# A change to a kernel

A Trainium2 kernel in raw Bass. Each change is traced through the code before it is run; then its result is given, and at the end why.

## The inputs

From the reference program:

~~~python
kernel_name = 'mk_decoder_preln_d1_seqx_r2_e878f8'
~~~

The reference program's inputs, by name, type and shape:

~~~text
x: float32 [16, 224, 512]
ctx_768: float32 [16, 750, 384]
mask_BxS2_bf1: bool [16, 750]
L0_attn_W_in: float32 [3072, 512]
L0_attn_b_in: float32 [3072]
L0_attn_W_out: float32 [512, 1024]
L0_attn_b_out: float32 [512]
L0_xattn_Wq: float32 [512, 512]
L0_xattn_Wk: float32 [384, 512]
L0_xattn_Wv: float32 [384, 512]
L0_xattn_Wo: float32 [512, 512]
L0_ffn_router_w: float32 [8, 512]
L0_ffn_wg: float32 [8, 512, 2048]
L0_ffn_wu: float32 [8, 512, 2048]
L0_ffn_wd: float32 [8, 2048, 512]
~~~

## The kernel

This version passes the check below. Parts that the changes do not touch are left out, as marked.

~~~python
import concourse.bass as bass
from concourse import mybir
from contextlib import ExitStack
import numpy as np
F32 = mybir.dt.float32
F32R = mybir.dt.float32r
I32 = mybir.dt.int32
U32 = mybir.dt.uint32
ALU = mybir.AluOpType
ACT = mybir.ActivationFunctionType
AX = mybir.AxisListType
B, T, D = 16, 224, 512
N = B * T
P = 128
HT = T // 2
KD = D // P
EPS = 1e-5
SH, SD = 16, 64
SG = SH // 4
SV = SH * SD
# ... lines 21 to 32 left out
class Opening:
    def __init__(self, c, nc):
# ... lines 35 to 46 left out
        self.q_st = place("q_st", W, [P, XH, T], F32R)
# ... lines 48 to 63 left out
        self.ident = c.enter_context(nc.sbuf_tensor("ident", [P, P], F32))
        def sem(name):
            return c.enter_context(nc.semaphore(name))
# ... lines 67 to 71 left out
def self_attention(nc, x, ctx, cmask, w_in, b_in, w_out, b_out, w_q, w_k, w_v, router_w, cst, x1, x1n, obias, op):
    with ExitStack() as outer:
        def sb(stack, name, shape, dt=F32):
            return stack.enter_context(nc.sbuf_tensor(name, shape, dt))
        def sem(name):
            return outer.enter_context(nc.semaphore(name))
        ident, win_hi, win_lo = op.ident, op.win_hi, op.win_lo
        wout_hi = sb(outer, "wout_hi", [P, SV // P, D], F32R)
        wout_lo = sb(outer, "wout_lo", [P, SV // P, D], F32R)
        bias = sb(outer, "bias", [P, 24])
# ... lines 82 to 233 left out
        with ExitStack() as c:
# ... lines 235 to 242 left out
            mx = [sb(c, f"mx{i}", [HT, 2, 2]) for i in range(2)]
# ... lines 244 to 246 left out
            pj = c.enter_context(nc.psum_tensor("pj", [P, 512], F32))
            pv = [c.enter_context(nc.psum_tensor(f"pv{i}", [P, 512], F32)) for i in range(2)]
            psS = [c.enter_context(nc.psum_tensor(f"psS{i}", [P, 512], F32)) for i in range(2)]
            psT = [c.enter_context(nc.psum_tensor(f"psT{i}", [P, 512], F32)) for i in range(2)]
            psY = c.enter_context(nc.psum_tensor("psY", [P, 512], F32))
            xres_loaded, xres_ready, stored = sem("xres_loaded"), sem("xres_ready"), op.stored
            qk_full, qk_out, turned, rope, qk_ready = (sem(n) for n in ("qk_full", "qk_out", "turned", "rope", "qk_ready"))
            s_full, s_taken, p_ready, recip, pn_ready = (sem(n) for n in ("s_full", "s_taken", "p_ready", "recip", "pn_ready"))
            t_full, pt_ready, y_full, y_high, y_ready = (sem(n) for n in ("t_full", "pt_ready", "y_full", "y_high", "y_ready"))
            v_full, v_out, o_full, o_ready = (sem(n) for n in ("v_full", "v_out", "o_full", "o_ready"))
            normed, n_stored = sem("normed"), op.n_stored
            swapped = [sem(f"swapped{i}") for i in range(4)]
# ... lines 259 to 270 left out
            with nc.Block() as block:
                @block.sync
                def _(sp):
# ... lines 274 to 297 left out
                    def open_cross():
# ... lines 299 to 301 left out
                        sp.dma_start(op.mk8[:], cmask[0:1, :].to_broadcast((P, S2))).then_inc(op.m_loaded, 16)
                        sp.dma_start(op.rw[:], router_w).then_inc(op.rw_loaded, 16)
                        sp.dma_start(op.ctxt[:], ctx.rearrange("b (k p) d -> b p k d", p=KR)[0]).then_inc(op.c_loaded, 16)
# ... lines 305 to 330 left out
                def _(pe):
# ... lines 332 to 343 left out
                    def project_v(part, h, o):
                        rows, cols = slice(h * HT, (h + 1) * HT), slice(2 * SV + part * 512, 2 * SV + part * 512 + 512)
# ... lines 346 to 349 left out
                    def project_out(part, h, o):
                        rows = slice(h * HT, (h + 1) * HT)
# ... lines 352 to 356 left out
                    def scores(t, par):
                        pe.wait_ge(qk_ready, t + 1)
                        if not below(t, 1):
                            pe.wait_ge(s_taken, 2 * t)
                        hi, lo = qk_hi[par], qk_lo[par]
                        for h in range(2):
                            n, q, to = HT * (h + 1), slice(h * HT, h * HT + HT), h * HT
                            for a, b_ in ((hi, hi), (hi, lo), (lo, hi)):
                                for hd in range(2):
                                    rows = slice(hd * SD, hd * SD + SD)
# ... lines 367 to 459 left out
                def _(act):
                    def out_x(b, h, o):
                        act.wait_ge(x_turned, 2 * b + h + 1)
                        act.activation(xT_hi[:, :, h * HT:(h + 1) * HT],
                                       o[:, 0:KD * HT].rearrange("p (k c) -> p k c", k=KD), ACT.Copy).then_inc(x_high, 1)
                    def out_qk(t, u):
# ... lines 466 to 468 left out
                        for s in range(2):
                            act.activation(qk[u % 4][:, s, :], pj[:, s * T:(s + 1) * T], ACT.Identity,
                                           bias=bias[:, s * 8 + u:s * 8 + u + 1]).then_inc(qk_out, 1)
                    def out_v(n, part, h):
                        act.wait_ge(v_full, n + 1)
                        act.activation(v[:, h, part * 512:part * 512 + 512], pv[h][0:HT, :], ACT.Copy).then_inc(v_out, 1)
                    def exps(t, par):
                        for hd in range(2):
                            act.wait_ge(s_taken, 2 * t + hd + 1)
                            act.activation(pr[par][:, hd, 0:HT], pr[par][:, hd, 0:HT], ACT.Exp, bias=mx[par][:, hd, 0:1], scale=-1.0,
                                           accum_out=sums[par][:, hd, 0:1])
                            act.activation(pr[par][:, hd, HT:3 * HT], pr[par][:, hd, HT:3 * HT], ACT.Exp, bias=mx[par][:, hd, 1:2],
                                           scale=-1.0, accum_out=sums[par][:, hd, 1:2]).then_inc(p_ready, 1)
                    def out_p(t, par):
                        if not below(t, 2):
                            act.wait_ge(y_full, t - 1)
                        for hd in range(2):
                            act.wait_ge(t_full, 2 * t + hd + 1)
                            act.activation(pt[par][:, hd, :], psT[hd][0:HT, 0:3 * HT], ACT.Copy).then_inc(pt_ready, 1)
                    def high_y(t, u):
                        act.wait_ge(y_full, t + 1)
                        act.activation(yT_hi[:, u, :], psY[:, 0:T], ACT.Copy).then_inc(y_high, 1)
# ... lines 491 to 494 left out
                    def batch(b, first, last):
                        t = PAIRS * b
                        for u in range(PAIRS):
# ... lines 498 to 510 left out
                            if u == 4 and not last:
                                out_x(b + 1, 0, pv[0])
                                out_x(b + 1, 1, pj)
                            if u >= 6 and last:
                                high_w(u - 6)
                    def high_w(i):
                        act.wait_ge(op.w_loaded[i], 16)
                        act.activation((op.wq, op.wk, op.wv)[i][0][:], op.raws[i][:], ACT.Copy).then_inc(op.w_hi, 1)
# ... lines 519 to 524 left out
                def _(pool):
                    pool.wait_ge(const_loaded, 48)
                    def turn_at(t, u, n):
                        i = u % 4
                        pool.wait_ge(swapped[i], 64 * n + 64)
                        pool.tensor_tensor(qks[i][:], qks[i][:], cos[:].unsqueeze(1).to_broadcast((P, 2, T)), ALU.mult)
                        pool.tensor_tensor(qk[i][:], qk[i][:], ssin[:].unsqueeze(1).to_broadcast((P, 2, T)), ALU.mult).then_inc(turned, 1)
                    def add_bias(b):
                        pool.wait_ge(xres_loaded, 16 * b + 16)
                        pool.tensor_tensor(xres[:], xres[:], obias[:].unsqueeze(1).to_broadcast((HT, 2, D)), ALU.add).then_inc(xres_ready, 1)
# ... lines 535 to 546 left out
                    pool.memset(op.q_st[96:99, :, :].bitcast(F32), 1.0).then_inc(xres_ready, 1)
                    pool.wait_ge(xres_ready, B + 1)
                @block.vector
                def _(dve):
# ... lines 551 to 562 left out
                    def rotate(t, u):
                        i, par = u % 4, u % 2
                        dve.wait_ge(turned, t + 1)
                        dve.tensor_tensor(qk[i][:], qk[i][:], qks[i][:], ALU.add).then_inc(rope, 1)
# ... lines 567 to 572 left out
                    def mask_max(t, par):
# ... lines 574 to 577 left out
                        for hd in range(2):
                            for h in range(2):
                                n, to = HT * (h + 1), h * HT
                                m = dve.tensor_tensor_reduce(pr[par][:, hd, to:to + n], psS[hd][0:HT, to:to + n], mask[:, h, 0:n],
                                                             -SD ** -0.5, -NEG, ALU.add, ALU.min, mx[par][:, hd, h:h + 1])
                            m.then_inc(s_taken, 1)
# ... lines 584 to 594 left out
                    def residual(b, h):
                        dve.wait_ge(xres_ready, b + 1)
                        dve.wait_ge(o_full, 2 * b + h + 1)
                        dve.tensor_tensor(xres[:, h, :], pv[h][0:HT, :], xres[:, h, :], ALU.add).then_inc(o_ready, 1)
                    rotate(0, 0)
                    def batch(b, first, last):
                        t = PAIRS * b
                        for u in range(PAIRS):
# ... lines 603 to 617 left out
                            if u == 4 and not last:
                                low_x(b + 1, 0, pv[0])
                                low_x(b + 1, 1, pj)
# ... lines 621 to 649 left out
S2, C = 750, 384
KB = 6
KR = S2 // KB
CD = C // P
XH, XD = 16, 32
HALF = S2 // 2
KHALF = (slice(0, 374), slice(374, 750))
# ... lines 657 to 667 left out
BANKS = 3
class Bank:
    def __init__(self, at, b, per_batch):
        self.bank = at % BANKS
        self.n = at + b * per_batch
        self.before = at // BANKS + b * (per_batch // BANKS)
        self.after = self.before + 1
# ... lines 675 to 687 left out
def split_no(b, name):
    def among(names):
        return [n for n in names if n[0] in "XCQK"]
    if isinstance(b, int) and b == -1:
        return among(U_PRE).index(name)
    start = len(among(U_PRE))
    if isinstance(b, int) and b == B - 1:
# ... lines 695 to 700 stand in the diff
    with ExitStack() as outer:
        def sb(stack, name, shape, dt=F32):
            return stack.enter_context(nc.sbuf_tensor(name, shape, dt))
        def sem(name):
            return outer.enter_context(nc.semaphore(name))
        wq, wk, wv, wo, ident, rw = op.wq, op.wk, op.wv, op.wo, op.ident, op.rw
        rwT = sb(outer, "rwT", [P, KD, E])
        with ExitStack() as c:
            xt, xres, ctxt, q_st, mk8 = op.xt, op.xres, op.ctxt, op.q_st, op.mk8
            xT = [sb(c, f"x_xT{i}", [P, KD, T], F32R) for i in range(2)]
            cT = [sb(c, f"cT{i}", [P, CD, S2], F32R) for i in range(2)]
            qT = [sb(c, f"qT{i}", [P, KD, T], F32R) for i in range(2)]
            kT = [[sb(c, f"kT{p}{i}", [P, S2], F32R) for i in range(2)] for p in range(2)]
            k_st = [sb(c, f"k_st{i}", [P, S2], F32R) for i in range(8)]
            v = sb(c, "x_v", [KR, KB, D])
# ... lines 716 to 723 stand in the diff
            xr = sb(c, "x_xr", [HT, 2, D])
            xrT = [sb(c, "x_xrT0", [P, KD, HT]), op.xrT1]
            stats, mv, lnw = sb(c, "x_stats", [HT, 2, 6]), sb(c, "x_mv", [HT, 2, 2]), sb(c, "x_lnw", [HT, 8])
            pj = [c.enter_context(nc.psum_tensor(f"x_pj{i}", [P, 512], F32)) for i in range(BANKS)]
            psS = c.enter_context(nc.psum_tensor("x_psS", [P, 2, 512], F32))
            psE = [c.enter_context(nc.psum_tensor(f"x_psE{i}", [P, 512], F32)) for i in range(2)]
            psYZ = c.enter_context(nc.psum_tensor("x_psYZ", [P, 512], F32))
            psY, psZ = psYZ[:, 0:T], psYZ[:, T:2 * T]
            gate, filled, zeroed, stored, rw_turned, rw_out, wo_loaded = (
                sem("x_" + n) for n in ("gate", "filled", "zeroed", "stored", "rw_turned", "rw_out", "wo_loaded"))
# ... lines 734 to 739 stand in the diff
            newton = sem("x_newton")
            last_sum, last_out, last_added = (sem("x_" + n) for n in ("last_sum", "last_out", "last_added"))
            last_norm = sem("x_last_norm")
            pj_free = [sem(f"x_pj_free{i}") for i in range(BANKS)]
            k_placed = [sem(f"k_placed{j}") for j in range(4)]
            q_placed = [sem(f"q_placed{j}") for j in range(2)]
# ... lines 746 to 749 left out
            cv = ctx.rearrange("b (k p) d -> b p k d", p=KR)
# ... lines 751 to 764 left out
            with nc.Block() as block:
                @block.sync
                def _(sp):
                    def load_x(b, turned=None):
                        if turned is not None:
                            hold(sp, gate, pj_full, turned.n + 1)
                        sp.dma_start(xt[:], at(nv, b, "o p h d -> (o p) h d")).then_inc(x_loaded, 16)
                    def load_ctx(b):
# ... lines 773 to 775 left out
                        sp.dma_start(mk8[:], cmask[b:b + 1, :].to_broadcast((P, S2)) if isinstance(b, int)
                                     else cmask[bass.ds(b, 1), :].to_broadcast((P, S2))).then_inc(m_loaded, 16)
# ... lines 778 to 782 left out
                    def store(b, u):
                        hold(sp, gate, pj_free[u.bank], u.after)
# ... lines 785 to 788 left out
                    def place_k(t, b, g, units):
                        for u in units:
                            hold(sp, gate, pj_free[u.bank], u.after)
                        if g == 0:
                            hold(sp, gate, mask_step, 3 * b + 3)
                        if below(t, 1):
                            sp.wait_ge(zeroed, 1)
                        for j in range(4):
# ... lines 797 to 800 left out
                            slot, src = k_st[4 * (g % 2) + j], kT[g % 2]
                            rows = slice(32 * j, 32 * j + 32)
                            sp.dma_start(slot[0:32, :].bitcast(F32), src[0][rows, :].bitcast(F32)).then_inc(k_placed[j], 16)
                            sp.dma_start(slot[32:64, :].bitcast(F32), src[1][rows, :].bitcast(F32)).then_inc(k_placed[j], 16)
                            sp.dma_start(slot[64:96, :].bitcast(F32), src[0][rows, :].bitcast(F32)).then_inc(k_placed[j], 16)
                            if g < 2:
                                sp.dma_start(slot[96:97, :].bitcast(F32), mk[96:97, :]).then_inc(k_placed[j], 16)
                    def place_q(b, half, units):
                        for u in units:
                            hold(sp, gate, pj_free[u.bank], u.after)
                        if not below(b, 1):
                            hold(sp, gate, st_full, 48 * b - 24 + 24 * half)
                        for j in range(4):
                            rows = slice(32 * j, 32 * j + 32)
                            for s, p in enumerate((0, 0, 1)):
                                sp.dma_start(q_st[32 * s:32 * s + 32, 8 * half + j:8 * half + 8:4, :].bitcast(F32),
                                             qT[p][rows, 2 * half:2 * half + 2, :].bitcast(F32)).then_inc(q_placed[half], 16)
# ... lines 818 to 851 left out
                    sp.dma_start(ov[B - 1], xres[:]).then_inc(stored, 16)
                    sp.wait_ge(xr_ready, 2 * B - 1)
                    sp.wait_ge(last_norm, 1)
                    sp.dma_start(rv[B - 1], xr[:]).then_inc(xr_stored, 16)
                    hold(sp, gate, stored, 16 * B)
# ... lines 857 to 867 stand in the diff
                            n, out = 4 * t + j, ptsum[4 * (g % 2) + j]
                            pool.wait_ge(exp_done, 3 * n + 3)
                            pool.tensor_tensor(part[:], pt[j][:, 0, :], pt[j][:, 1, :], ALU.add).then_inc(parted, 1)
                            pool.wait_ge(parted, 2 * n + 1)
                            pool.tensor_tensor(part[:], part[:], pt[j][:, 2, :], ALU.add).then_inc(parted, 1)
# ... lines 873 to 875 left out
                            pool.tensor_tensor(out[:], part[:, 0:T], part[:, T:2 * T], ALU.add).then_inc(pt_summed, 1)
                            pool.wait_ge(pt_summed, n + 1)
                    def root(b, i):
# ... lines 879 to 886 left out
                        pool.tensor_scalar(a, a, -0.5, 1.5, ALU.mult, ALU.add).then_inc(newton, 1)
# ... lines 888 to 904 left out
                def _(pe):
                    def bank(u):
                        if not (isinstance(u.before, int) and u.before == 0):
                            pe.wait_ge(pj_free[u.bank], u.before)
                        return pj[u.bank]
                    def done(u):
                        pe.wait_ge(pj_free[u.bank], u.after)
                    def turn_x(u, b, h):
                        pe.wait_ge(x_loaded, 16 * b + 16)
                        o = bank(u)
                        for k in range(KD):
                            m = pe.transpose(o[:, k * HT:(k + 1) * HT], xt[:, h, k * P:(k + 1) * P], ident[0:HT, 0:HT])
                        m.then_inc(pj_full, 1)
                    def turn_ctx(u, b, k, s):
                        pe.wait_ge(c_loaded, 16 * b + 16)
                        o = bank(u)
                        for i in range(3):
                            m = pe.transpose(o[:, i * KR:(i + 1) * KR], ctxt[:, 3 * s + i, k * P:(k + 1) * P], ident[0:KR, 0:KR])
                        m.then_inc(pj_full, 1)
                    def project_q(u, i, *x_units):
# ... lines 925 to 930 left out
                        m.then_inc(pj_full, 1)
                    def project_k(u, g, s, *c_units):
                        for x in c_units:
                            done(x)
                        o, cols, rows = bank(u), slice(g * P, (g + 1) * P), KHALF[s]
                        for k in range(CD):
                            m = mm3(pe, o[:, 0:rows.stop - rows.start], (wk[0][:, k, cols], wk[1][:, k, cols]),
                                    (cT[0][:, k, rows], cT[1][:, k, rows]), k == 0, k == CD - 1)
                        m.then_inc(pj_full, 1)
                    def project_v(u, half, r):
                        o, rows, cols = bank(u), slice(r * KR, (r + 1) * KR), slice(half * 256, half * 256 + 256)
                        for k in range(CD):
                            m = mm3(pe, o[0:KR, 0:256], (cT[0][:, k, rows], cT[1][:, k, rows]), (wv[0][:, k, cols], wv[1][:, k, cols]),
                                    k == 0, k == CD - 1)
                        m.then_inc(pj_full, 1)
                    def project_out(u, b, h):
# ... lines 947 to 950 left out
                        m.then_inc(pj_full, 1)
                    def turn_rows(u, b, h, wait=True):
# ... lines 953 to 955 left out
                        for k in range(KD):
                            m = pe.transpose(o[:, k * HT:(k + 1) * HT], xr[:, h, k * P:(k + 1) * P], ident[0:HT, 0:HT])
                        m.then_inc(pj_full, 1)
                    def route(u, *n_units):
                        for x in n_units:
                            done(x)
                        o = bank(u)
                        for h in range(2):
                            for k in range(KD):
# ... lines 965 to 976 stand in the diff
                            pe.wait_ge(s_taken, n)
                        for s in range(2):
                            m = pe.matmul(psS[0:HT, s, 0:376], q_st[0:97, head, h * HT:(h + 1) * HT],
                                          k_st[4 * (g % 2) + j][0:97, SHALF[s]], start=True, stop=True)
                        m.then_inc(s_full, 1)
                    def shifted(t, g, j, units):
                        for i in units:
                            n = 12 * t + 3 * j + i
                            if not below(n, 2):
                                pe.wait_ge(exp_done, n - 1)
# ... lines 987 to 994 stand in the diff
                        if not below(t, 1):
                            pe.wait_ge(y_ready, t)
                        for r in range(KB):
                            for j in range(4):
                                head = 4 * g + j
                                m = pe.matmul(psY[32 * j:32 * j + 32, 0:T], v[:, r, head * XD:(head + 1) * XD],
                                              pt[j][:, r // 2, (r % 2) * T:(r % 2 + 1) * T], start=(r == 0), stop=(r == KB - 1))
                        m.then_inc(y_full, 1)
                    def totals(t, g):
# ... lines 1004 to 1008 left out
                        for j in range(4):
                            m = pe.matmul(psZ[32 * j:32 * j + 32, 0:T], ones[:], ptsum[4 * (g % 2) + j][:], start=True, stop=True)
                        m.then_inc(z_full, 1)
                    pe.wait_ge(op.rw_loaded, 16)
                    for k in range(KD):
                        m = pe.transpose(psYZ[:, k * E:(k + 1) * E], rw[:, k * P:(k + 1) * P], ident[0:E, 0:E])
# ... lines 1015 to 1027 left out
                    pe.wait_ge(zeroed, 1)
# ... lines 1029 to 1130 left out
                    def last_project(h, k):
                        m = pe.matmul(psS[0:HT, h, :], yT[:, k, h * HT:(h + 1) * HT], wo[:, k, :], start=(k == 0), stop=(k == KD - 1))
# ... lines 1133 to 1161 left out
                def _(act):
                    def full(u):
                        act.wait_ge(pj_full, u.n + 1)
                        return pj[u.bank]
                    def high_x(u, h):
                        o = full(u)
                        act.activation(xT[0][:, :, h * HT:(h + 1) * HT], o[:, 0:4 * HT].rearrange("p (k t) -> p k t", k=KD),
                                       ACT.Copy).then_inc(hi_done, 1)
                    def high_ctx(u, k, s):
                        o = full(u)
                        act.activation(cT[0][:, k, s * HALF:(s + 1) * HALF], o[:, 0:HALF], ACT.Copy).then_inc(hi_done, 1)
                    def high_q(u, b, i):
# ... lines 1174 to 1177 left out
                        o = full(u)
                        act.activation(qT[0][:, i, :], o[:, 0:T], ACT.Copy, scale=valid[:, 0:1]).then_inc(hi_done, 1)
                    def high_k(u, b, g, s):
                        if s == 0 and not below(4 * b + g, 2):
                            for j in range(4):
                                act.wait_ge(k_placed[j], placed(b, g - 2) if g > 1 else placed(b - 1, g + 2))
                        o, cols = full(u), KHALF[s]
                        act.activation(kT[g % 2][0][:, cols], o[:, 0:cols.stop - cols.start], ACT.Copy).then_inc(hi_done, 1)
# ... lines 1186 to 1196 stand in the diff
                                for j in range(4):
                                    act.wait_ge(k_placed[j], placed(b - 1, 1))
                            act.wait_ge(m_loaded, 16 * b + 16)
                            act.activation(mk[:], mk8[:], ACT.Copy).then_inc(mask_step, 1)
                        elif i == 1:
                            act.wait_ge(valid_done, b + 1)
                            act.wait_ge(mask_step, 3 * b + 1)
                            act.activation(mk[96:97, :], mk[96:97, :], ACT.Copy, scale=BIG, bias=-BIG).then_inc(mask_step, 1)
                        else:
                            act.wait_ge(mask_step, 3 * b + 2)
                            act.activation(mk[96:97, :], mk[96:97, :], ACT.Copy, scale=valid[96:97, :]).then_inc(mask_step, 1)
                    def normalise(b, halves=range(2)):
# ... lines 1209 to 1214 left out
                        for h in halves:
                            act.activation(xr[:, h, :], xres[:, h, :], ACT.Identity, bias=lnw[:, 6 + h:7 + h],
                                           scale=lnw[:, 2 + h:3 + h]).then_inc(xr_ready, 1)
                    def out_rows(u, h):
                        o = full(u)
                        act.activation(xrT[h][:], o[:, 0:4 * HT].rearrange("p (k t) -> p k t", k=KD), ACT.Copy).then_inc(pj_free[u.bank], 1)
                    def out_logits(u, b):
                        o = full(u)
                        dst = logits[:, 2 * b:2 * b + 2, :] if isinstance(b, int) else logits[:, bass.ds(2 * b, 2), :]
                        act.activation(dst, o[0:HT, 0:2 * E].rearrange("p (h e) -> p h e", h=2), ACT.Copy).then_inc(pj_free[u.bank], 1)
                    def exps(t, j, units):
# ... lines 1226 to 1228 left out
                        for i in units:
                            act.wait_ge(st_full, 3 * n + i + 1)
                            act.activation(pt[j][:, i, :], psE[(j + i) % 2][0:KR, 0:2 * T], ACT.Exp,
                                           scale=XD ** -0.5).then_inc(exp_done, 1)
# ... lines 1233 to 1235 left out
                    act.activation(rwT[:], psYZ[:, 0:KD * E].rearrange("p (k e) -> p k e", k=KD), ACT.Copy).then_inc(rw_out, 1)
# ... lines 1237 to 1249 left out
                    def body(b, first, last):
# ... lines 1251 to 1324 left out
                                elif g == 2 and not last:
                                    high_q(U("Q1"), b + 1, 1)
                                    high_ctx(U("C11"), 1, 1)
                        for g in range(4):
                            n, prev = t + g, not (first and g == 0)
# ... lines 1330 to 1341 stand in the diff
                        exps(n - 1, j, range(3))
                    for h in range(2):
                        out_rows(unit_of(B - 1, f"N{h}_14"), h)
                    out_logits(unit_of(B - 1, "L_14"), B - 2)
                    normalise(B - 1, [0])
# ... lines 1347 to 1349 left out
                def _(dve):
                    def any_key(b):
                        dve.wait_ge(mask_step, 3 * b + 1)
                        dve.tensor_reduce(valid[:], mk[:], AX.X, ALU.max).then_inc(valid_done, 1)
                    def hi_ready(b, name):
                        dve.wait_ge(hi_done, split_no(b, name) + 1)
                    def low_x(b, h):
# ... lines 1357 to 1359 left out
                        dve.tensor_tensor(xT[1][:, :, cols], pj[u.bank][:, 0:4 * HT].rearrange("p (k t) -> p k t", k=KD),
                                          xT[0][:, :, cols].bitcast(F32), ALU.subtract).then_inc(pj_free[u.bank], 1)
                    def low_ctx(b, k, s):
# ... lines 1363 to 1365 left out
                        dve.tensor_tensor(cT[1][:, k, cols], pj[u.bank][:, 0:HALF], cT[0][:, k, cols].bitcast(F32),
                                          ALU.subtract).then_inc(pj_free[u.bank], 1)
                    def low_q(b, i):
                        u = unit_of(b, f"Q{i}")
                        hi_ready(b, f"Q{i}")
                        dve.scalar_tensor_tensor(qT[1][:, i, :], pj[u.bank][:, 0:T], valid[:, 0:1], qT[0][:, i, :].bitcast(F32),
                                                 ALU.mult, ALU.subtract).then_inc(pj_free[u.bank], 1)
                    def low_k(b, g, s):
                        u, cols = unit_of(b, f"K{g}{s}"), KHALF[s]
                        hi_ready(b, f"K{g}{s}")
                        dve.tensor_tensor(kT[g % 2][1][:, cols], pj[u.bank][:, 0:cols.stop - cols.start],
# ... lines 1377 to 1388 stand in the diff
                        dve.reciprocal(rz[:, cols], psZ[:, cols]).then_inc(recip, 1)
                    def out_y(t, g, out=None):
                        dve.wait_ge(recip, 2 * t + 2)
                        if out is not None:
                            dve.wait_ge(pj_full, out.n + 1)
                        dve.tensor_tensor(yT[:, g, :], psY, rz[:], ALU.mult).then_inc(y_ready, 1)
                    def residual(u, b, h):
                        dve.wait_ge(xres_loaded, 16 * b + 16)
                        dve.wait_ge(pj_full, u.n + 1)
                        dve.tensor_tensor(xres[:, h, :], pj[u.bank][0:HT, :], xres[:, h, :], ALU.add).then_inc(pj_free[u.bank], 1)
                    def router_norm(b, part, units=None):
                        k = RLN_STEPS * b + (10 if isinstance(b, int) and b == B - 1 else 0)
                        a, y, w, shift = (lnw[:, 2 * i:2 * i + 2] for i in range(4))
                        if part == 0:
                            for h in range(2):
                                if units is None:
                                    dve.wait_ge(last_added, h + 1)
                                else:
                                    hold(dve, gate, pj_free[units[h].bank], units[h].after)
                                dve.bn_stats(stats[:, h, :], xres[:, h, :]).then_inc(rln, 1)
                        elif part == 1:
                            hold(dve, gate, rln, k + 2)
                            for h in range(2):
                                dve.bn_aggr(mv[:, h, :], stats[:, h:h + 1, :]).then_inc(rln, 1)
                            dve.wait_ge(rln, k + 4)
                            dve.tensor_scalar(w, mv[:, :, 1], EPS, None, ALU.add).then_inc(rln, 1)
                        elif part == 2:
                            dve.wait_ge(rln, k + 5)
# ... lines 1417 to 1422 stand in the diff
                    for s in range(2):
                        for k in range(CD):
                            low_ctx(-1, k, s)
                    for i in range(2):
                        low_q(-1, i)
# ... lines 1428 to 1500 left out
                    def root(n):
                        a, y, w, shift = (lnw[:, 2 * i:2 * i + 2] for i in range(4))
                        for i in range(3):
# ... lines 1504 to 1508 left out
                            dve.scalar_tensor_tensor(y, a, 1.5, y, ALU.add, ALU.mult).then_inc(rln, 1)
# ... lines 1510 to 1512 left out
                    def normalise(b, halves, count):
                        dve.wait_ge(xr_stored, 16 * b)
                        for h in halves:
                            dve.tensor_scalar(xr[:, h, :], xres[:, h, :], lnw[:, 2 + h:3 + h], lnw[:, 6 + h:7 + h], ALU.mult,
                                              ALU.add).then_inc(count, 1)
# ... lines 1518 to 1525 left out
                    dve.tensor_reduce(ptsum[7][:], pt[3][:].rearrange("p a (s t) -> p t (a s)", s=2), AX.X, ALU.add).then_inc(last_sum, 1)
# ... lines 1527 to 1530 left out
                    for h in range(2):
                        dve.wait_ge(last_out, h + 1)
                        dve.tensor_tensor(xres[:, h, :], psS[0:HT, h, :], xres[:, h, :], ALU.add).then_inc(last_added, 1)
# ... lines 1534 to 1539 left out
                    dve.wait_ge(pj_full, u.n + 1)
                    dve.tensor_copy(xrT[1][:], pj[u.bank][:, 0:4 * HT].rearrange("p (k t) -> p k t", k=KD)).then_inc(pj_free[u.bank], 1)
# ... lines 1542 to 1544 left out
SLOT_TILES = -(-CAP // P)
# ... lines 1546 to 1549 left out
NT = N // HT
# ... lines 1551 to 1577 left out
def experts(nc, out, w_g, w_u, w_d, cst, rows_w, logits):
    with ExitStack() as c:
        def sb(name, shape, dt=F32):
            return c.enter_context(nc.sbuf_tensor(name, shape, dt))
        def sem(name):
            return c.enter_context(nc.semaphore(name))
        def psum(name):
            return c.enter_context(nc.psum_tensor(name, [P, 512], F32))
        consts = sb("r_consts", [P, C_END - 1024])
        ident = sb("r_ident", [P, P])
# ... lines 1588 to 1591 left out
        prob, rest, pick, weight = (sb("g_" + n, [HT, NT, E]) for n in ("prob", "rest", "pick", "weight"))
# ... lines 1593 to 1601 left out
        value = sb("value", [HT, 2, P, 2, SLOT_TILES], BF16)
# ... lines 1603 to 1620 left out
        load = {m: [sem(f"load_{m}{i}") for i in range(2)] for m in "gud"}
        names = ("gate", "gu_hi", "gu_lo", "d_hi", "d_lo", "up", "silu", "mul", "h_hi", "h_lo", "d_used", "y_full", "y_out",
                 "x_up", "x_hi", "x_lo", "wcol", "gidx", "xg", "cur", "scat", "sidx")
        S = {n: sem("e_" + n) for n in names}
        first_rows = [sem(f"first_rows{t}") for t in range(SLOT_TILES)]
        names = ("c_loaded", "step", "shifted", "exped", "sorted", "w_ready", "w_stored", "w_turned", "counted", "summed", "totals",
                 "carried", "placed", "pos_turned", "one_ready", "one_used", "tabled", "same_ready")
        c_loaded, step, shifted, exped, sorted_, w_ready, w_stored, w_turned, counted, summed, totals, carried, placed, pos_turned, \
            one_ready, one_used, tabled, same_ready = (sem("g_" + n) for n in names)
# ... lines 1630 to 1645 left out
        with nc.Block() as block:
            @block.sync
            def _(sp):
                def sl(view, e, dims):
                    return view[e] if isinstance(e, int) else view[bass.ds(e, 1)].rearrange(dims)
                def fetch_up(e, f, i, first):
                    n = FT * e + f
                    cols = slice(f * P, f * P + P) if isinstance(f, int) else bass.ds(f * P, P)
                    for k, (m, src, dst) in enumerate((("g", w_g, raw_g), ("u", w_u, raw_u))):
# ... lines 1655 to 1680 left out
                sp.dma_start(ident[:], cst[:, 0:P]).then_inc(c_loaded, 16)
# ... lines 1682 to 1699 left out
            def _(pool):
# ... lines 1701 to 1716 left out
                def expert(e, last):
                    pool.wait_ge(tabled, 2 * e + 2 if below(e, 2) else 6)
                    pool.tensor_copy(sidx[:], rows_of(scatter_rows, e)).then_inc(S["sidx"], 1)
                    for t in range(SLOT_TILES):
                        rows, k, cols, end = rows_now(t)
# ... lines 1722 to 1738 left out
                    for t in range(SLOT_TILES):
                        hold(pool, S["gate"], S["y_out"], SLOT_TILES * e + t + 1)
                        rows, _, cols, end = rows_now(t)
# ... lines 1742 to 1750 left out
            def _(pe):
# ... lines 1752 to 1840 left out
                def expert(e, j, last):
# ... lines 1842 to 1848 left out
                    def step(m, i, f):
# ... lines 1850 to 1868 left out
            def _(act):
                def high(m, i, value, raw, hi, count):
                    act.wait_ge(load[m][i % 2], value)
                    act.activation(hi[i % 2][:], raw[i][:], ACT.Copy).then_inc(S[count], 1)
                def step(n, e, f, next_=True, turned=None):
# ... lines 1874 to 1927 left out
            def _(dve):
# ... lines 1929 to 2021 left out
                def tables(lo, hi, rows):
# ... lines 2023 to 2027 left out
                    full, rest = slice(0, SLOT_TILES - 1), SLOT_TILES - 1
# ... lines 2029 to 2143 left out
~~~

## The check

Each version is built for the chip and then run in the instruction-level simulator with its race detector on. The run must end, and the outputs must be finite and agree with the reference within bounds. A version can fail by a data race, a semaphore race, a deadlock, NaN or inf, wrong values, a read of memory that it has not written, or a refusal by the build. The simulator fills memory that was never written with NaN and refuses most reads of bytes that still belong to an earlier tile.

## Change 1, to the kernel above

~~~diff
--- before.py
+++ after.py
@@ -695,6 +695,8 @@
         return start + len(among(UNITS)) * (B - 1) + among(U_LAST).index(name)
     return start + len(among(UNITS)) * b + among(UNITS).index(name)
 E = 8
+MROWS = 1 + 2 * 2 * 2
+M_END = 96 + MROWS
 RLN_STEPS = 2 + 2 + 3
 NEWTON_STEPS = 3 * 4 + 2
 def cross_attention(nc, x1, x1n, ctx, cmask, w_o, router_w, cst, x2, rows_w, logits, op):
@@ -716,8 +718,8 @@
             ones = sb(c, "x_ones", [KR, XD])
             valid = sb(c, "valid", [P, 1])
             mk = sb(c, "mk", [P, S2])
-            mx = sb(c, "x_mx", [HT, 4, 2])
-            less = sb(c, "x_less", [P, 1])
+            mx = sb(c, "x_mx", [HT, 2, M_END])
+            sel, pick = sb(c, "x_sel", [P, 5]), sb(c, "x_pick", [P, 6])
             pt = [op.pt[0], sb(c, "x_pt1", [KR, 3, 2 * T]), op.pt[2], op.pt[3]]
             part, yT, rz = op.part, op.yT, op.rz
             ptsum = [sb(c, f"ptsum{i}", [KR, T]) for i in range(8)]
@@ -734,6 +736,7 @@
             x_loaded, c_loaded, m_loaded, xres_loaded = op.x_loaded, op.c_loaded, op.m_loaded, op.xres_loaded
             pj_full, hi_done, s_full, s_taken, m_high, valid_done = (
                 sem("x_" + n) for n in ("pj_full", "hi_done", "s_full", "s_taken", "m_high", "valid_done"))
+            m_twice = sem("x_m_twice")
             st_full, exp_done, y_full, z_full, recip, y_ready, mask_step, parted, pt_summed = (
                 sem("x_" + n) for n in ("st_full", "exp_done", "y_full", "z_full", "recip", "y_ready", "mask_step", "parted", "pt_summed"))
             rln, xr_ready, xr_stored = (sem("x_" + n) for n in ("rln", "xr_ready", "xr_stored"))
@@ -857,11 +860,27 @@
                     hold(sp, gate, xr_stored, 16 * B)
                 @block.gpsimd
                 def _(pool):
-                    fills = [(ones[:], 1.0), (less[:], -1.0), (less[96:97, :], 0.0)]
-                    fills += [(k[96:99, :].bitcast(F32), 1.0) for k in k_st]
-                    for n, (f, value) in enumerate(fills):
-                        pool.memset(f, value).then_inc(filled, 1)
-                        pool.wait_ge(filled, n + 1)
+                    def unit_cols(a, step):
+                        return ident[:, 97 + a:97 + a + step + 1:step]
+                    def add(out, a, b, n):
+                        pool.tensor_tensor(out, a, b, ALU.add).then_inc(filled, 1)
+                        pool.wait_ge(filled, n)
+                    add(pick[:, 0:2], unit_cols(0, 4), unit_cols(1, 4), 1)
+                    add(pick[:, 2:4], unit_cols(2, 4), unit_cols(3, 4), 2)
+                    add(pick[:, 4:6], pick[:, 0:2], pick[:, 2:4], 3)
+                    for j, k in enumerate(k_st):
+                        pool.tensor_copy(k[96:M_END, :],
+                                         pick[96:M_END, 4 + j % 2:5 + j % 2].to_broadcast((MROWS, S2))).then_inc(filled, 1)
+                        pool.wait_ge(filled, 4 + j)
+                    add(sel[:, 0:2], unit_cols(2, 1), unit_cols(6, 1), 12)
+                    add(sel[:, 2:4], unit_cols(0, 1), unit_cols(4, 1), 13)
+                    add(sel[:, 2:4], sel[:, 2:4], sel[:, 0:2], 14)
+                    pool.tensor_scalar(sel[:, 2:4], sel[:, 2:4], -1.0, None, ALU.mult).then_inc(filled, 1)
+                    pool.wait_ge(filled, 15)
+                    pool.memset(mx[:], 0.0).then_inc(filled, 1)
+                    pool.wait_ge(filled, 16)
+                    pool.memset(ones[:], 1.0).then_inc(filled, 1)
+                    pool.wait_ge(filled, 17)
                     pool.nop().then_inc(zeroed, 1)
                     def sum_blocks(t, g, heads=range(4)):
                         for j in heads:
@@ -965,12 +984,9 @@
                                 m = pe.matmul(o[0:HT, h * E:(h + 1) * E], xrT[h][:, k, :], rwT[:, k, :], start=(k == 0), stop=(k == KD - 1))
                         m.then_inc(pj_full, 1)
                     def turn_max(u, t, i):
-                        pe.wait_ge(s_taken, 8 * t + 4 * i + 4)
+                        pe.wait_ge(m_twice, 2 * t + i + 1)
                         o = bank(u)
-                        for n in range(4):
-                            m = pe.transpose(o[:, n * HT:(n + 1) * HT], mx[:, 2 * i + n // 2, n % 2:n % 2 + 1].to_broadcast((HT, P)),
-                                             ident[0:HT, 0:HT])
-                        m.then_inc(pj_full, 1)
+                        pe.transpose(o[0:M_END, 0:HT], mx[:, i, :], ident[0:HT, 0:HT]).then_inc(pj_full, 1)
                     def scores(t, g, j, h):
                         n, head = 8 * t + 2 * j + h, 4 * g + j
                         if not below(n, 1):
@@ -987,8 +1003,8 @@
                             for s in range(2):
                                 r = 2 * i + s
                                 m = pe.matmul(psE[(j + i) % 2][0:KR, s * T:(s + 1) * T],
-                                              k_st[4 * (g % 2) + j][0:99, r * KR:(r + 1) * KR],
-                                              q_st[0:99, 4 * g + j, :], start=True, stop=True)
+                                              k_st[4 * (g % 2) + j][0:M_END, r * KR:(r + 1) * KR],
+                                              q_st[0:M_END, 4 * g + j, :], start=True, stop=True)
                             m.then_inc(st_full, 1)
                     def values(t, g):
                         pe.wait_ge(exp_done, 12 * t + 12)
@@ -1186,11 +1202,16 @@
                     def out_v(u, half, r):
                         o = full(u)
                         act.activation(v[:, r, half * 256:half * 256 + 256], o[0:KR, 0:256], ACT.Copy).then_inc(pj_free[u.bank], 1)
+                    def max_twice(t, i):
+                        act.wait_ge(s_taken, 8 * t + 4 * i + 4)
+                        rows = mx[:, i, 97:M_END].rearrange("p (j a h) -> p j a h", j=2, a=2)
+                        act.activation(rows[:, :, 1, :], rows[:, :, 0, :], ACT.Copy).then_inc(m_twice, 1)
                     def high_max(u, g, i):
-                        o = full(u)
-                        act.activation(q_st[96:99, 4 * g + 2 * i:4 * g + 2 * i + 2, :],
-                                       o[96:99, 0:2 * T].rearrange("p (j t) -> p j t", j=2), ACT.Identity,
-                                       bias=ident[96:99, 96:97], scale=ident[96:99, 98:99]).then_inc(m_high, 1)
+                        o, head = full(u), 4 * g + 2 * i
+                        for h in range(2):
+                            act.activation(q_st[96:M_END, head:head + 2, h * HT:(h + 1) * HT],
+                                           o[96:M_END, 0:HT].unsqueeze(1).to_broadcast((MROWS, 2, HT)), ACT.Identity,
+                                           bias=ident[96:M_END, 96:97], scale=sel[96:M_END, h:h + 1]).then_inc(m_high, 1)
                     def mask(b, i):
                         if i == 0:
                             if not below(b, 1):
@@ -1330,12 +1351,17 @@
                             for j in range(4):
                                 if prev:
                                     exps(n - 1, j, range(3) if j == 3 else (0, 1))
+                                    if j == 0:
+                                        max_twice(n - 1, 1)
                                 first_gap(g, j)
                                 if prev and j < 3:
                                     exps(n - 1, j, (2,))
                                 second_gap(g, j)
+                                if j == 2:
+                                    max_twice(n, 0)
                     all_batches(act, body)
                     n = 4 * B
+                    max_twice(n - 1, 1)
                     exps(n - 1, 0, range(3))
                     high_max(unit_of(B - 1, "M1_4"), 3, 1)
                     for j in range(1, 4):
@@ -1377,12 +1403,16 @@
                                           kT[g % 2][0][:, cols].bitcast(F32), ALU.subtract).then_inc(pj_free[u.bank], 1)
                     def maximum(t, j, h):
                         dve.wait_ge(s_full, 8 * t + 2 * j + h + 1)
-                        dve.tensor_reduce(mx[:, j, h:h + 1], psS[0:HT, :, 0:376], AX.XY, ALU.max).then_inc(s_taken, 1)
+                        at_col = 97 + 4 * (j % 2) + h
+                        dve.tensor_reduce(mx[:, j // 2, at_col:at_col + 1], psS[0:HT, :, 0:376], AX.XY, ALU.max).then_inc(s_taken, 1)
                     def low_max(u, n, g, i):
-                        dve.wait_ge(m_high, n)
-                        rows = q_st[96:99, 4 * g + 2 * i:4 * g + 2 * i + 2, :]
-                        dve.scalar_tensor_tensor(rows, pj[u.bank][96:99, 0:2 * T].rearrange("p (j t) -> p j t", j=2),
-                                                 less[96:99, 0:1], rows.bitcast(F32), ALU.mult, ALU.add).then_inc(pj_free[u.bank], 1)
+                        head = 4 * g + 2 * i
+                        for h in range(2):
+                            dve.wait_ge(m_high, 2 * n - 1 + h)
+                            rows = q_st[96:M_END, head:head + 2, h * HT:(h + 1) * HT]
+                            m = dve.scalar_tensor_tensor(rows, pj[u.bank][96:M_END, 0:HT].unsqueeze(1).to_broadcast((MROWS, 2, HT)),
+                                                         sel[96:M_END, 2 + h:3 + h], rows.bitcast(F32), ALU.mult, ALU.add)
+                        m.then_inc(pj_free[u.bank], 1)
                     def invert(t, i):
                         dve.wait_ge(z_full, t + 1)
                         cols = slice(i * HT, i * HT + HT)
@@ -1417,6 +1447,7 @@
                             dve.tensor_scalar(y.bitcast(I32), w.bitcast(I32), 1, None, ALU.arith_shift_right).then_inc(rln, 1)
                             dve.wait_ge(rln, k + 6)
                             dve.tensor_scalar(y.bitcast(I32), y.bitcast(I32), -1.0, float(0x5F3759DF), ALU.mult, ALU.add).then_inc(rln, 1)
+                    dve.wait_ge(zeroed, 1)
                     any_key(0)
                     for h in range(2):
                         low_x(-1, h)
~~~

### Trace

1. Hunks in order.
- Constants: `MROWS` = 9, `M_END` = 105.
- `mx` goes from [112,4,2] to [112,2,105]; `less` is removed; `sel` [128,5] and `pick` [128,6] are new.
- New semaphore `m_twice`.
- Pool opening: builds `pick`, writes `k[96:105,:]` of eight `k_st` by `tensor_copy`, builds `sel`, zeroes `mx`, fills `ones`; `filled` runs to 17.
- `turn_max`: waits `m_twice`; one transpose into `o[0:105, 0:112]`.
- `shifted`: contraction 0:99 becomes 0:105.
- ACT: new `max_twice`; `high_max` has two activations, `m_high` doubles.
- ACT schedule: three call sites of `max_twice`.
- DVE: `maximum` writes column `97+4*(j%2)+h`; `low_max` has two ops.
- DVE start: `wait_ge(zeroed, 1)`.

2. Values of `pick` and `sel`. Write eN for column N of `ident`. `unit_cols(a, step)` is `ident[:, 97+a : 97+a+step+1 : step]`, columns 97+a and 97+a+step; the largest is 104, in bounds.
- pick0 = e97+e98, pick1 = e101+e102, pick2 = e99+e100, pick3 = e103+e104; pick4 = rows 97..100, pick5 = rows 101..104.
- sel0 = e99+e103, sel1 = e100+e104. sel2 = -(e97+e101+e99+e103), sel3 = -(e98+e102+e100+e104). Column 4 of `sel` is never written and never read: the reads are `h` and `2+h`, at most 3.
- `filled`: 1, 2, 3, then 4..11 for `k_st`, 12, 13, 14, 15, 16, 17. Every op is followed by a wait at its own count, so each pool read-after-write is ordered by a semaphore.

3. Arithmetic. `mx[:, i, 97+4*jj+2*a+h]`: `maximum` writes a=0, `max_twice` copies to a=1 (the rearrange of 8 columns is j=2, a=2, h=2). After the transpose, partition 97+4jj+2a+h holds the maximum M for head jj, half h; partition 96 holds the zero from the memset.
- `high_max`, half h: row 96 = 0·0+1 = 1; a=1 rows of half h = M rounded to F32R; other rows 0.
- `low_max`, half h: a=0 row = -M; a=1 row = -M+round(M); other rows 0; row 96 stays 1.
- `k_st[4*(g%2)+j]` takes pick4 or pick5 by list index parity, equal to j%2; head 4g+2i+jj has j%2 = jj. So only the rows of the own head count. The sum is round(-M)+(round(M)-M) = -M under symmetric rounding. The old rows 97 and 98 gave -M and -M+round(M) likewise, and the shift is common to numerator and total in any case. Row 96 of `k_st` is first 0, then the mask from `place_k`, which waits `zeroed` for `below(t, 1)`. The numbers agree.

4. Are rows 99..104 of `q_st` written before `shifted` reads them? `self_attention` sets only `q_st[96:99]`. `scores` reads `0:97`, unchanged. `high_max` writes `96:105` for both heads and both halves, and `low_max` follows. The PE wait on the M unit before `shifted` is left out; the increment of `pj_free[u.bank]` remains one per unit and now sits on the h=1 op, the last DVE op. The h=0 op precedes it on the same FIFO engine. The PSUM region read, `o[96:105, 0:112]`, lies inside what the transpose wrote, and `mx` columns 0..96 are zeros from the memset.

5. Operand legality. Partition starts are 96 with 9 partitions, or 0. In `low_max` one tensor input is PSUM, one SBUF at 96, pointer scalar `sel` at 96: one PSUM input, equal SBUF starts. Pool touches SBUF only. The `k_st` write is now typed F32R rather than an F32 bitcast; how the builder treats an F32R output on GpSimd is something the Trainium skill does not say, so this remains a risk and is not counted as a finding. Space grows by about 850 bytes per partition; the total cannot be formed.

6. `m_high`: two increments per `high_max`. The n-th call gives 2n-1 and 2n, and `low_max` waits `2*n-1+h`. The old wait was `n`, the same one-based count. A new pair overlaps: DVE `low_max` h=0 may run while ACT runs `high_max` h=1. In SBUF they touch disjoint columns of `q_st` (0:112 against 112:224). In PSUM they do not separate; see step 8.

7. `m_twice` and `s_taken`. ACT order: body(0) g=0, j=2: (0,0) gives 1; g=1, j=0: (0,1) gives 2; j=2: (1,0) gives 3; for b≥1, g=0, j=0: (t-1,1); after the loop (63,1) gives 128. `turn_max(t,i)` waits 2t+i+1: 1, 2, 3, …, 128. The counts match.
- Deadlock? `max_twice(n,0)` waits `s_taken` ≥ 8n+4, where `turn_max` waited before; `high_max` for that pair already needed it and must come after. The relative place of `max_twice` and `high_max` in `first_gap`/`second_gap` is left out. The tail shows `max_twice(n-1,1)` before `high_max("M1_4")`, the right order.
- Overwrite of `mx[:, i]` by `maximum` of the next group waits on `s_full`, from later PE `scores`; their order against `turn_max` is in the omitted PE body. The printed lines show no fault there.
- `memset(mx)` precedes DVE's writes by the new `dve.wait_ge(zeroed, 1)`. `zeroed` comes from a `nop` after the wait at 17, so everything has completed. ACT reads `sel` after `pj_full` from PE, which waited `zeroed`.

8. The PSUM bank of an M unit. ACT issues two reads of `o[96:105, 0:112]`, `o = pj[u.bank]`, each with `.then_inc(m_high, 1)`. DVE runs `wait_ge(m_high, 2*n-1+h)` then reads `pj[u.bank][96:105, 0:112]`.
- First unit, n=1: h=0 waits `m_high` ≥ 1, met when ACT's first activation completes. ACT's second activation reads the same bank, partitions 96..104, and has no wait on DVE; DVE's h=0 op has no wait on the value 2.
- Last unit, n=128: wait at 255, ACT's second read raises 256. Same shape at every n.
- Before the change ACT's single read ended before DVE's single read began, through `wait_ge(m_high, n)`. Elsewhere in the printed code the pairs are serial too: `hi_ready` before each `low_*` read.
- Is a read beside a read harmless? The Trainium skill, "PSUM — Partial Sum Buffer", states that any two different engines on one bank and one 32-partition quadrant at once collide, a ScalarE read with a VectorE read included, and that readers then get wrong data. Both reads here lie in quadrant 3 (96..127) of one bank, on the same columns.
- Could an earlier DVE wait close it? DVE's preceding instructions would need to wait on something ACT raises after the second activation. The only increment tied to it is `m_high` = 2n, awaited only after the h=0 op. The DVE body is left out, and no printed line orders the two.
So ACT's h=1 read and DVE's h=0 read of one bank and quadrant are unordered at the first M unit.

9. Weighing. Values, initialisation and semaphore counts close in steps 2, 3, 4, 6 and 7. The F32R output on GpSimd is an open build risk with no printed rule against it. The missing order in step 8 is in the printed lines and holds for all 128 units; it is first met at the first M unit of batch 0. The remaining doubt is whether the detector reports a read-against-read bank conflict by ordering or only on overlap in time; if DVE arrives late each time and only overlap counts, the run would pass. The forecast is a PSUM bank conflict reported as a data race.

Verdict before the run: it fails with a data race (chance of passing: 35 in 100).

### Result

The version failed with a data race.

~~~text
PsumBankConflict: PSUM bank conflict (core 0): DVE READ(x_pj1) and the earlier Activation READ(x_pj1) both use PSUM bank 1, partitions 96-127, and nothing orders them: the earlier instruction is Activation instruction #1313 and engine DVE is only synchronized with Activation instructions through #1312.
Prior Instruction I-9338 : ACT Activation out=[dt.float32r@q_st_59_set+344176:[[3584, 9], [224, 2], [1, 112]]] in=[dt.float32@x_pj1_set+49152:[[512, 9], [0, 2], [1, 112]], dt.float32@ident_set+12384:[[128, 9], [1, 1]], dt.float32@x_sel_set+481:[[5, 9], [1, 1]], 0] func=ActivationFunctionType.Identity  update:S[x_m_high]++1
Current Instruction I-10696 : DVE TensorScalarPtr wait:S[x_m_high]>=1 out=[dt.float32r@q_st_59_set+344064:[[3584, 9], [224, 2], [1, 112]]] in=[dt.float32@x_pj1_set+49152:[[512, 9], [0, 2], [1, 112]], dt.float32@x_sel_set+482:[[5, 9], [1, 1]], dt.float32@q_st_59_set+344064:[[3584, 9], [224, 2], [1, 112]]] op0=AluOpType.mult reverse0=False op1=AluOpType.add reverse1=False apply_transpose=False is_tensor_scalar_addr=False is_scalar_tensor_tensor=True is_tensor_tensor_scan=False negate_second_output=False 
~~~

## Trying a fix

Step 8 found this fault: DVE I-10696 is `low_max` at h=0, released by `x_m_high` >= 1, and Activation I-9338 is the second read of `high_max`, both on `x_pj1`, bank 1, partitions 96-127. A repair must make the first DVE read wait for both increments, 2n.

~~~diff
--- before.py
+++ after.py
@@ -1408,6 +1408,6 @@
                     def low_max(u, n, g, i):
                         head = 4 * g + 2 * i
+                        dve.wait_ge(m_high, 2 * n)
                         for h in range(2):
-                            dve.wait_ge(m_high, 2 * n - 1 + h)
                             rows = q_st[96:M_END, head:head + 2, h * HT:(h + 1) * HT]
                             m = dve.scalar_tensor_tensor(rows, pj[u.bank][96:M_END, 0:HT].unsqueeze(1).to_broadcast((MROWS, 2, HT)),
~~~

With the wait at 2n before the loop, both ACT reads of an M unit end before either DVE read begins, at all 128 units. No count or increment changes, and ACT's second activation needs nothing from DVE between the two, so no deadlock arises. What may still show is a fault that the first one hid: the order of `mx` writes against the transpose in left-out schedule lines, or the F32R copies on Pool. These weigh less than the closed fault. Chance of passing: 77 in 100.

The patched version passed the check.

The run confirms that the wait at `2 * n` leaves no order fault that the check reports, and that neither risk in the forecast, the order of `mx` writes or the F32R copies on Pool, stops this version; it was not run on a chip. The patch cures the fault. The wait at `2 * n` is not the only possible repair, as the try has it: a wait of ScalarE's second read on VectorE's first would order the two as well. It gives up only the overlap of VectorE's first read with ScalarE's second, which was the conflict itself. No other printed place has this slip.

## Why change 1 failed

The rule that decides the case comes from the Trainium skill, "PSUM — Partial Sum Buffer": two engines on one bank and one 32-partition quadrant at the same time collide, a read against a read included. Before the change, `high_max` held one activation, and `wait_ge(m_high, n)` kept the two reads serial. By that page a chip would be harmed too: overlapping reads raise `PSUM_COLLISION` and mostly return wrong data (not run).

The trace in hindsight. The forecast before the first run was right, and step 8, which decided it, holds. Step 9's doubt is settled: the checker objects to missing order ("nothing orders them"), with no overlap in time required. Step 5's risks about the F32R output on GpSimd and about space are settled for the build, since the patched version keeps both and passes. Steps 4 and 7 rested on left-out PE and ACT bodies, and the pass shows no fault there. Step 6 took `n` as one-based from left-out callers, and the wait printed in the message agrees.

To carry over. When one ScalarE read of a PSUM bank is split into several with a semaphore increment each, check that every VectorE read of that bank and quadrant is ordered against each of them, for instance by a wait for the last one; reads that overlap in time collide.
